# A change to a kernel

A Trainium2 kernel in raw Bass. Each change is traced through the code before it is run; then its result is given, and at the end why.

## The inputs

From the reference program:

~~~python
kernel_name = 'mk_conv_preact_d1_conv_nhwc256_78d74f'
_drawn_inputs = setup_inputs
def setup_inputs(seed: int = 0):
    np.random.seed(seed)
    _w = jnp.asarray
    def _rec_inputs():
        import jax
        import jax.numpy as jnp
        _gk = jax.random.key(seed)
        x = -0.0003929 + 0.9999 * jax.random.normal(jax.random.fold_in(_gk, 1), (1, 256, 256, 256), jnp.float32)
        return x
    x = _rec_inputs()
    def _L0_conv_setup():
        import jax, jax.numpy as jnp
        import numpy as np
        EPS = 1e-05
        def _to_heads(x, B, s, i, h, d):
            return jnp.transpose(x.reshape(B, s, i, h, d), (0, 2, 3, 1, 4))
        key = jax.random.key(seed)
        ks = jax.random.split(key, 8)
        B, s, i, c = (1, 256, 256, 256)
        h, d = (8, 32)
        m = jax.random.normal(ks[0], (B, s, i, c), dtype=jnp.float32)
        msa_mask = jnp.ones((B, s, i), dtype=jnp.float32)
        sc = 1.0 / np.sqrt(c)
        return {'m': m, 'msa_mask': msa_mask, 'ln_w': jnp.ones((c,), jnp.float32), 'ln_b': jnp.zeros((c,), jnp.float32), 'wq': jax.random.normal(ks[1], (h * d, c), jnp.float32) * sc, 'wk': jax.random.normal(ks[2], (h * d, c), jnp.float32) * sc, 'wv': jax.random.normal(ks[3], (h * d, c), jnp.float32) * sc, 'wg': jax.random.normal(ks[4], (h * d, c), jnp.float32) * sc, 'bg': jnp.zeros((h * d,), jnp.float32), 'wo': jax.random.normal(ks[5], (c, h * d), jnp.float32) * sc, 'bo': jnp.zeros((c,), jnp.float32)}
    _L0_conv_all = _L0_conv_setup()
    _L0_conv_in = {k: v for k, v in _L0_conv_all.items() if k in ('msa_mask', 'ln_w', 'ln_b', 'wq', 'wk', 'wv', 'wg', 'bg', 'wo', 'bo', )}
    del _L0_conv_all
    return {
        "x": x,
        "L0_conv_msa_mask": _L0_conv_in["msa_mask"],
        "L0_conv_ln_w": _L0_conv_in["ln_w"],
        "L0_conv_ln_b": _L0_conv_in["ln_b"],
        "L0_conv_wq": _L0_conv_in["wq"],
        "L0_conv_wk": _L0_conv_in["wk"],
        "L0_conv_wv": _L0_conv_in["wv"],
        "L0_conv_wg": _L0_conv_in["wg"],
        "L0_conv_bg": _L0_conv_in["bg"],
        "L0_conv_wo": _L0_conv_in["wo"],
        "L0_conv_bo": _L0_conv_in["bo"],
    }
def setup_inputs(seed=0):
    import zlib
    import numpy as np
    out = dict(_drawn_inputs(seed))
    spreads = {'L0_conv_ln_w': (1.0, 0.2),
     'L0_conv_ln_b': (0.0, 0.1),
     'L0_conv_bg': (0.0, 2.0),
     'L0_conv_bo': (0.0, 0.1)}
    factors = {}
    for name, (base, spread) in spreads.items():
        noise = np.random.default_rng([zlib.crc32(name.encode()), seed]).standard_normal(out[name].shape)
        drawn = base * np.exp(spread * noise) if base else spread * noise
        out[name] = jnp.asarray(drawn.astype(out[name].dtype))
    for name, factor in factors.items():
        out[name] = (out[name] * factor).astype(out[name].dtype)
    return out
~~~

## The kernel

This version passes the check below. Parts that the changes do not touch are left out, as marked.

~~~python
import concourse.bass as bass
from concourse import mybir
import numpy as np
from contextlib import ExitStack
F32 = mybir.dt.float32
F32R = mybir.dt.float32r
ALU = mybir.AluOpType
ACT = mybir.ActivationFunctionType
X = mybir.AxisListType.X
P = 128
HEAD_DIM = 32
GROUPS = 32
GN_EPS = 1e-5
LN_EPS = 1e-5
MASKED = -1e9
STAT_TOKENS = 32
MASK_ROW = 96
SHIFT_ROW = 97
ROWS_MAX = 97
ROWS_ALL = 99
BANK = {("zt", 0): 0, ("zt", 1): 1, ("q", 0): 1, ("q", 1): 0, ("k", 0): 1, ("k", 1): 0, ("v", 0): 1, ("v", 1): 0,
        ("g", 0): 1, ("g", 1): 0, ("out", 0): 1, ("out", 1): 0}
KINDS = ("zt", "q", "k", "v", "g", "out", "m")
PASSES = ((0, 0), (0, 1), (1, 0))
def build_msa(nc, x, mask, ln_w, ln_b, wq, wk, wv, wg, bg, wo, bo, out):
    _, S, I, C = x.shape
    HD = wq.shape[0]
    NQ = S // P
    NC = C // P
    NM = HD // P
    NH = HD // HEAD_DIM
    PAIRS = I // 2
    STAT_TILES = S * I // (P * STAT_TOKENS)
    GC = C // GROUPS
    MT = I // P
    assert (NQ, NC, NM, NH, MT) == (2, 2, 2, 8, 2) and PAIRS % 2 == 0 and PAIRS >= 6
    SCALE = float(HEAD_DIM) ** -0.5
    LAST = 2 * PAIRS - 1
# ... lines 39 to 41 left out
    mask_rows = nc.dram_tensor("mask_rows", [I, S], F32).ap()
    ones_rows = nc.dram_tensor("ones_rows", [P, 32], F32).ap()
    rsum_rows = [nc.dram_tensor(f"rsum_rows{b}", [P, P], F32).ap() for b in range(2)]
    ctx = ExitStack()
    with ctx:
        def sb(name, shape, dt=F32):
            return ctx.enter_context(nc.sbuf_tensor(name, shape, dt))
        def sem(name):
            return ctx.enter_context(nc.semaphore(name))
        ident = sb("ident", [P, P])
        mean_mat = sb("mean_mat", [P, P])
        minus_half = sb("minus_half", [P, 4])
# ... lines 54 to 75 left out
        TILE = STAT_TOKENS * C
        stack_at = nc.sbuf_base
        stack_home = sb("stack_home", [P, 4, NH * 2 * S])
        xs = nc.alloc_sbuf_tensor_at("xs", [P, 2, TILE], F32, offset=stack_at)
        STACK_BYTES = NH * 2 * S * 4
        qs = [nc.alloc_sbuf_tensor_at(f"qs{b}", [P, NH, 2 * S], F32R, offset=stack_at + b * STACK_BYTES) for b in range(2)]
        ks = [nc.alloc_sbuf_tensor_at(f"ks{b}", [P, NH, 2 * S], F32R, offset=stack_at + (2 + b) * STACK_BYTES)
              for b in range(2)]
        probs_at = nc.sbuf_base
        probs_home = sb("probs_home", [P, NM * NQ * 4 * S])
        probs = nc.alloc_sbuf_tensor_at("probs", [P, NM, NQ, 4, S], F32, offset=probs_at)
        w_nat = {n: nc.alloc_sbuf_tensor_at(f"w_nat_{n}", [P, NM, C], F32, offset=probs_at + i * NM * C * 4)
                 for i, n in enumerate("qkvgo")}
        w_tmp = nc.alloc_sbuf_tensor_at("w_tmp", [P, NM, C], F32, offset=probs_at + 5 * NM * C * 4)
        mask_bias = nc.alloc_sbuf_tensor_at("mask_bias", [P, NQ, I], F32, offset=probs_at + 6 * NM * C * 4)
# ... lines 91 to 94 left out
        STAGE_BYTES = NM * 2 * S * 4
        stage = {(n, part): nc.alloc_sbuf_tensor_at(f"stage_{n}{part}", [P, NM, 2 * S], F32R,
                                                    offset=stage_at + (2 * i + part) * STAGE_BYTES)
                 for i, n in enumerate("qk") for part in range(2)}
        gn_stats = nc.alloc_sbuf_tensor_at("gn_stats", [P, GROUPS, STAT_TILES, 6], F32, offset=stage_at)
        mask_t = nc.alloc_sbuf_tensor_at("mask_t", [P, MT, S], F32, offset=stage_at + 3 * STAGE_BYTES)
        key_sums = sb("key_sums", [P, NM, 4, S])
        xt = sb("xt", [P, NQ, 2, C])
        xb = sb("xb", [P, 2, NQ, 2, C])
        xn = sb("xn", [P, NQ * 2, C])
        row_stats = sb("row_stats", [P, NQ * 2, 6])
        row_mv = sb("row_mv", [P, NQ * 2, 2])
        row_rstd = sb("row_rstd", [P, NQ * 2])
        zt = [sb("zt_hi", [P, NC, 2 * S], F32R), sb("zt_lo", [P, NC, 2 * S], F32R)]
        vt = [sb(f"v{b}", [P, 2, NQ, HD]) for b in range(2)]
        gt = [sb(f"gt{b}", [P, NM, 2 * S]) for b in range(2)]
        neg_max = sb("neg_max", [P, NQ, NH])
        shift = sb("shift", [NH, 2, S], F32R)
        rsum = sb("rsum", [P, P])
        rsum_all = sb("rsum_all", [P, 2, NM, S])
        og_raw = sb("og_raw", [P, NM, S])
        og = sb("og", [P, NM, S])
        ogt = [[sb(f"og_hi{b}", [P, NM, S], F32R), sb(f"og_lo{b}", [P, NM, S], F32R)] for b in range(2)]
        psum = ctx.enter_context(nc.psum_tensor("psum", [P, 8, 512], F32))
        st_psum = psum[:, 0:2, :]
        sm_psum = psum[:, 2:4, :]
        o_psum = psum[:, 4, :]
        sum_psum = psum[:, 5, 0:P]
        m_psum = psum[0:NH, 5, P:P + S]
        job_psum = [psum[:, 6, :], psum[:, 7, :]]
        s_const = sem("s_const")
        s_consts_loaded = sem("s_consts_loaded")
        s_weights_loaded = sem("s_weights_loaded")
        s_stat_x = [sem(f"s_stat_x{b}") for b in range(2)]
        s_stat_used = sem("s_stat_used")
        s_dve = sem("s_dve")
        s_pool = sem("s_pool")
        s_w_folded = sem("s_w_folded")
        s_w_transposed = sem("s_w_transposed")
        s_mask_t = sem("s_mask_t")
        s_mask_stored = sem("s_mask_stored")
# ... lines 136 to 141 left out
        s_gn_var = sem("s_gn_var")
        s_setup = sem("s_setup")
        s_x = sem("s_x")
        s_xres = [sem(f"s_xres{b}") for b in range(2)]
        s_stored = [sem(f"s_stored{b}") for b in range(2)]
        s_xb = sem("s_xb")
        s_affine = sem("s_affine")
        s_row_stats_own = sem("s_row_stats_own")
        s_row_stats = sem("s_row_stats")
        s_row_rstd = sem("s_row_rstd")
        s_z = sem("s_z")
        s_filled = {k: sem(f"s_{k}_filled") for k in KINDS}
        s_hi = {k: sem(f"s_{k}_hi") for k in ("zt", "q", "k", "m")}
        s_drained = {k: sem(f"s_{k}_drained") for k in KINDS}
        s_stack = [[sem(f"s_stack{b}_{g}") for g in range(4)] for b in range(2)]
        s_mask_row = [sem(f"s_mask_row{b}") for b in range(2)]
        s_sm = [sem(f"s_sm{h}") for h in range(2)]
        s_max = [sem(f"s_max{h}") for h in range(2)]
        s_shift = sem("s_shift")
        s_shift_row = sem("s_shift_row")
        s_st = sem("s_st")
        s_exp = sem("s_exp")
        s_o = sem("s_o")
        s_sums = sem("s_sums")
        s_key_sums = sem("s_key_sums")
        s_rsum = sem("s_rsum")
        s_rsum_stored = sem("s_rsum_stored")
        s_rsum_loaded = sem("s_rsum_loaded")
        s_og_raw = sem("s_og_raw")
        s_og = sem("s_og")
        s_og_hi = sem("s_og_hi")
        s_og_lo = sem("s_og_lo")
        block = ctx.enter_context(nc.Block())
        def over_pairs(eng, body):
            body(0, 0, 0, True, 9)
            body(1, 0, 1, False, 9)
            with eng.Fori(0, PAIRS // 2 - 3) as u:
                body(2 * u + 2, u + 1, 0, False, 9)
                body(2 * u + 3, u + 1, 1, False, 9)
            body(PAIRS - 4, PAIRS // 2 - 2, 0, False, 3)
            body(PAIRS - 3, PAIRS // 2 - 2, 1, False, 2)
            body(PAIRS - 2, PAIRS // 2 - 1, 0, False, 1)
            body(PAIRS - 1, PAIRS // 2 - 1, 1, False, 0)
        @block.sync
        def _(sp):
# ... lines 187 to 191 left out
            sp.dma_start(bg_col[:, :], bg.rearrange("(m p) -> p m", p=P),
                         allow_slow_non_contiguous=True).then_inc(s_consts_loaded, 16)
            sp.dma_start(mask_bias[:, :, :], mask.rearrange("b (q p) i -> p (b q) i", p=P)).then_inc(s_consts_loaded, 16)
            for b in range(2):
# ... lines 196 to 203 left out
            def load_x(pair):
                sp.dma_start(xt[:, :, :, :], x_cols[:, :, bass.ds(2 * pair, 2), :]).then_inc(s_x, 16)
            def load_residual(pair, half, par):
                sp.dma_start(xb[:, par], x_cols[:, :, bass.ds(2 * pair, 2), :]).then_inc(s_xres[par], 16)
            def store_out(pair, par):
                sp.wait_ge(s_drained["out"], 2 * pair + 2)
                sp.dma_start(out_cols[:, :, bass.ds(2 * pair, 2), :], xb[:, par]).then_inc(s_stored[par], 16)
            def stack_q(pair, par):
                sp.wait_ge(s_drained["q"], 2 * pair + 2)
                for g in range(4):
                    for at, part in enumerate((0, 0, 1)):
                        dst = qs[par][32 * at:32 * at + 32, :, :].rearrange("p (m g) t -> p m g t", g=4)[:, :, g, :]
                        sp.dma_start(dst.bitcast(F32), stage["q", part][32 * g:32 * g + 32, :, :].bitcast(F32))\
                          .then_inc(s_stack[par][g], 16)
            def stack_k(pair, par, blocks):
                sp.wait_ge(s_drained["k"], 2 * pair + 2)
                for g in blocks:
                    for at, part in enumerate((0, 1, 0)):
                        dst = ks[par][32 * at:32 * at + 32, :, :].rearrange("p (m g) t -> p m g t", g=4)[:, :, g, :]
                        sp.dma_start(dst.bitcast(F32), stage["k", part][32 * g:32 * g + 32, :, :].bitcast(F32))\
                          .then_inc(s_stack[par][g], 16)
            def load_mask(pair, par):
                src = mask_rows[bass.ds(2 * pair, 2), :].rearrange("c s -> (c s)").partition_broadcast(NH).unsqueeze(0)
                sp.dma_start(ks[par][MASK_ROW:MASK_ROW + 1, :, :].bitcast(F32), src).then_inc(s_mask_row[par], 16)
            def load_rsum(c, b):
                sp.wait_ge(s_rsum_stored, 16 * (c + 1))
                src = rsum_rows[b].rearrange("(a j) q -> a (j q)", j=2 * NM)
                sp.dma_start(rsum_all[:, b].rearrange("p m s -> p (m s)"),
                             src.unsqueeze(1).to_broadcast([32, 4, NM * S])).then_inc(s_rsum_loaded, 16)
# ... lines 233 to 254 left out
            def body(pair, half, par, first, left):
                if not (isinstance(pair, int) and pair < 2):
                    store_out(pair - 2, par)
                if left >= 1:
                    stack_k(pair + 1, 1 - par, (0,))
                if not first:
                    load_rsum(2 * pair - 1, 1)
                if left >= 1:
                    stack_k(pair + 1, 1 - par, (1, 2, 3))
                sp.wait_ge(s_stored[par], 16 * half + 1)
                load_residual(pair, half, par)
                load_rsum(2 * pair, 0)
                if left >= 4:
                    sp.wait_ge(s_affine, 2 * pair + 7)
                    load_x(pair + 4)
                if left >= 2:
                    sp.wait_ge(s_drained["q"], 2 * pair + 6)
                    load_mask(pair + 2, par)
                    stack_q(pair + 2, par)
            over_pairs(sp, body)
            load_rsum(LAST, 1)
            store_out(PAIRS - 2, 0)
            store_out(PAIRS - 1, 1)
            sp.wait_ge(s_stored[0], 16 * (PAIRS // 2) + 1)
            sp.wait_ge(s_stored[1], 16 * (PAIRS // 2) + 1)
        @block.gpsimd
        def _(pool):
            chain = [0]
            def link(ins):
                chain[0] += 1
                ins.then_inc(s_pool, 1)
                pool.wait_ge(s_pool, chain[0])
            link(nc.gpsimd.memset(ident[:, :], 0.0))
            link(nc.gpsimd.affine_select(out=ident[:, :], in_=ident[:, :], compare_op=ALU.not_equal, fill=1.0,
                                         base=0, pattern=[[-1, P]], channel_multiplier=1))
            nc.gpsimd.memset(mean_mat[:, :], 1.0 / P).then_inc(s_stored[0], 1)
            nc.gpsimd.memset(ln_eps[:, :], LN_EPS).then_inc(s_stored[1], 1)
            nc.gpsimd.memset(ones_col[:, :], 1.0)
            link(nc.gpsimd.memset(pick[:, :, :], 0.0))
            for j in range(4):
                nc.gpsimd.memset(pick[:, j, :].rearrange("p (r k) -> p r k", k=4)[:, :, j:j + 1], 1.0)
            nc.gpsimd.memset(minus_one[:, :], -1.0)
            nc.gpsimd.memset(minus_half[:, :], -0.5).then_inc(s_const, 1)
            pool.wait_ge(s_gn_var, 1)
            link(nc.gpsimd.tensor_scalar(gn_var[:, :], gn_var[:, :], GN_EPS, None, ALU.add))
            nc.gpsimd.tensor_tensor(gn_rstd[:, :], gn_var[:, :],
                                    minus_half[:, 0:1].to_broadcast([P, GROUPS]), ALU.pow).then_inc(s_gn_rstd, 1)
            pool.wait_ge(s_gn_rows, 1)
            def scale_x(pair):
                pool.wait_ge(s_x, 16 * (pair + 1))
                if not (isinstance(pair, int) and pair == 0):
                    pool.wait_ge(s_filled["zt"], 2 * pair)
                rows = gn_scale_row[:, :].unsqueeze(1).to_broadcast([P, NQ * 2, C])
                nc.gpsimd.tensor_tensor(xn[:, :, :], xt[:, :, :, :].rearrange("p q i c -> p (q i) c"), rows, ALU.mult)\
                         .then_inc(s_affine, 1)
            def shift_x(pair):
                pool.wait_ge(s_affine, 2 * pair + 1)
                shifts = gn_shift_row[:, :].unsqueeze(1).to_broadcast([P, NQ * 2, C])
                nc.gpsimd.tensor_tensor(xn[:, :, :], xn[:, :, :], shifts, ALU.add).then_inc(s_affine, 1)
            def affine(pair):
                scale_x(pair)
                shift_x(pair)
            def make_rstd(pair):
                pool.wait_ge(s_row_stats, pair + 1)
                nc.gpsimd.tensor_tensor(row_rstd[:, :], row_mv[:, :, 1], ln_eps[:, :], ALU.add).then_inc(s_row_rstd, 1)
                nc.gpsimd.tensor_tensor(row_minus[:, :], row_mv[:, :, 0], minus_one[:, :], ALU.mult).then_inc(s_row_rstd, 1)
                pool.wait_ge(s_row_rstd, 3 * pair + 2)
                nc.gpsimd.tensor_tensor(row_rstd[:, :], row_rstd[:, :], minus_half[:, :], ALU.pow)\
                         .then_inc(s_row_rstd, 1)
            def make_z(pair):
                for r in range(NQ * 2):
                    last = nc.gpsimd.tensor_scalar(xn[:, r, :], xn[:, r, :], row_minus[:, r:r + 1], row_rstd[:, r:r + 1],
                                                   ALU.add, ALU.mult)
                last.then_inc(s_z, 1)
            def carry_rstd(pair):
                pool.wait_ge(s_row_rstd, 3 * pair + 3)
                nc.gpsimd.tensor_tensor(pool_carrier[:, :], minus_half[:, 0:1], minus_half[:, 0:1], ALU.mult)
            def add_bo(pair, half, par):
                pool.wait_ge(s_xres[par], 16 * (half + 1))
                rows = xb[:, par].rearrange("p q i c -> p (q i) c")
                nc.gpsimd.tensor_tensor(rows, rows, bo_row[:, :].unsqueeze(1).to_broadcast([P, NQ * 2, C]), ALU.add)\
                         .then_inc(s_xb, 1)
            def normalise(c, b):
                if not (isinstance(c, int) and c == 0):
                    pool.wait_ge(s_og_lo, c)
                pool.wait_ge(s_rsum_loaded, 16 * (c + 1))
                pool.wait_ge(s_og_raw, c + 1)
                nc.gpsimd.tensor_tensor(og[:, :, :], og_raw[:, :, :], rsum_all[:, b], ALU.mult).then_inc(s_og, 1)
            def og_lo(c, b):
                pool.wait_ge(s_og_hi, c + 1)
                nc.gpsimd.tensor_tensor(ogt[b][1][:, :, :], og[:, :, :], ogt[b][0][:, :, :].bitcast(F32), ALU.subtract)\
                         .then_inc(s_og_lo, 1)
            def add_keys(c, m):
                pool.wait_ge(s_exp, 4 * c + 2 * m + 2)
                if not (isinstance(c, int) and c == 0):
                    pool.wait_ge(s_sums, c)
                nc.gpsimd.tensor_tensor(key_sums[:, m, :, :], probs[:, m, 0, :, :], probs[:, m, 1, :, :], ALU.add)\
                         .then_inc(s_key_sums, 1)
# ... lines 353 to 358 left out
            def body(pair, half, par, first, left):
                if left >= 2:
                    make_rstd(pair + 2)
                    if first:
                        carry_rstd(pair + 2)
                    else:
                        pool.wait_ge(s_row_rstd, 3 * (pair + 2) + 3)
                if not first:
                    og_lo(2 * pair - 2, 0)
                if left >= 2:
                    make_z(pair + 2)
                add_keys(2 * pair, 0)
                add_keys(2 * pair, 1)
                if not first:
                    normalise(2 * pair - 1, 1)
                    og_lo(2 * pair - 1, 1)
                if left >= 3:
                    scale_x(pair + 3)
                    shift_x(pair + 3)
                add_keys(2 * pair + 1, 0)
                add_keys(2 * pair + 1, 1)
                normalise(2 * pair, 0)
                add_bo(pair, half, par)
# ... lines 382 to 386 left out
        def _(act):
            def drain_hi(kind, number, pair, par):
                psb = job_psum[BANK[kind, number]]
                act.wait_ge(s_filled[kind], 2 * pair + number + 1)
                if kind == "zt":
                    nc.scalar.activation(zt[0][:, number, :], psb, ACT.Copy).then_inc(s_hi["zt"], 1)
                elif kind in ("q", "k"):
                    nc.scalar.activation(stage[kind, 0][:, number, :], psb, ACT.Identity,
                                         bias=bias[kind][:, number:number + 1]).then_inc(s_hi[kind], 1)
                elif kind == "g":
                    if not (isinstance(pair, int) and pair < 2):
                        act.wait_ge(s_og_raw, 2 * pair - 2)
                    nc.scalar.activation(gt[par][:, number, :], psb, ACT.Tanh, bias=bias["g"][:, number:number + 1],
                                         scale=0.5).then_inc(s_drained["g"], 1)
            def exps(c, unit):
                act.wait_ge(s_st, 4 * c + unit + 1)
                if unit == 0 and not (isinstance(c, int) and c == 0):
                    act.wait_ge(s_sums, c)
                    act.wait_ge(s_key_sums, 2 * c)
                nc.scalar.activation(probs[:, unit // 2, unit % 2, :, :].rearrange("p g q -> p (g q)"),
                                     st_psum.rearrange("p b n -> p (b n)"), ACT.Exp).then_inc(s_exp, 1)
            def send_shift(c, col, par):
                for r, made in enumerate((s_hi["m"], s_shift)):
                    act.wait_ge(made, c + 1)
                    dst = qs[par][SHIFT_ROW + r:SHIFT_ROW + r + 1, :, col * S:(col + 1) * S].bitcast(F32)
                    act.dma_start(dst, shift[:, r, :].bitcast(F32)).then_inc(s_shift_row, 16)
            def store_rsum(c, b):
                act.wait_ge(s_rsum, c + 1)
                act.dma_start(rsum_rows[b], rsum[:, :]).then_inc(s_rsum_stored, 16)
            def og_hi(c, b):
                act.wait_ge(s_og, c + 1)
                nc.scalar.activation(ogt[b][0][:, :, :], og[:, :, :], ACT.Copy).then_inc(s_og_hi, 1)
            act.wait_ge(s_setup, 1)
            for kind, number, pair in [("zt", 0, 0), ("zt", 1, 0), ("q", 0, 0), ("q", 1, 0), ("k", 0, 0), ("k", 1, 0),
                                       ("g", 0, 0), ("g", 1, 0)]:
                drain_hi(kind, number, pair, 0)
            send_shift(0, 0, 0)
            for kind, number in [("zt", 0), ("zt", 1), ("q", 0), ("q", 1), ("k", 0), ("k", 1)]:
                if (kind, number) in (("q", 0), ("k", 0)):
                    for g in range(4):
                        act.wait_ge(s_stack[0][g], 96)
                drain_hi(kind, number, 1, 1)
            def body(pair, half, par, first, left):
                c = 2 * pair
                exps(c, 0)
                if not first:
                    og_hi(c - 2, 0)
                exps(c, 1)
                if not first:
                    store_rsum(c - 1, 1)
                exps(c, 2)
                if left >= 1:
                    drain_hi("g", 0, pair + 1, 1 - par)
                exps(c, 3)
                if left >= 1:
                    drain_hi("g", 1, pair + 1, 1 - par)
                send_shift(c + 1, 1, par)
                if not first:
                    og_hi(c - 1, 1)
                c = 2 * pair + 1
                if left >= 2:
                    drain_hi("zt", 0, pair + 2, par)
                exps(c, 0)
                if left >= 2:
                    drain_hi("zt", 1, pair + 2, par)
                store_rsum(c - 1, 0)
                exps(c, 1)
                if left >= 2:
                    drain_hi("q", 0, pair + 2, par)
                exps(c, 2)
                if left >= 2:
                    drain_hi("q", 1, pair + 2, par)
                exps(c, 3)
                if left >= 2:
                    drain_hi("k", 0, pair + 2, par)
                if left >= 1:
                    send_shift(c + 1, 0, 1 - par)
                if left >= 2:
                    drain_hi("k", 1, pair + 2, par)
# ... lines 466 to 470 left out
        def _(dve):
            chain = [0]
            def link(ins):
                chain[0] += 1
                ins.then_inc(s_dve, 1)
                dve.wait_ge(s_dve, chain[0])
# ... lines 477 to 486 left out
            link(nc.vector.tensor_tensor(bias["g"][:, :], bias["g"][:, :], bg_col[:, :], ALU.add))
            link(nc.vector.tensor_scalar(bias["g"][:, :], bias["g"][:, :], 0.5, None, ALU.mult))
            link(nc.vector.tensor_scalar(w_nat["o"][:, :, :], w_nat["o"][:, :, :], 0.5, None, ALU.mult))
            link(nc.vector.tensor_scalar(keep[:, :, :], mask_bias[:, :, :], 0.0, None, ALU.is_gt))
            nc.vector.tensor_scalar(mask_bias[:, :, :], keep[:, :, :], -MASKED, MASKED, ALU.mult, ALU.add).then_inc(s_w_folded, 1)
            for n, name in enumerate("qkvgo"):
                dve.wait_ge(s_w_transposed, n + 1)
                ps = psum[:, n, :].rearrange("p (k n) -> p k n", k=NC)
                link(nc.vector.tensor_copy(w_tmp[:, :, :], ps))
                link(nc.vector.tensor_copy(w_hi[name][:, :, :], w_tmp[:, :, :]))
                link(nc.vector.tensor_tensor(w_lo[name][:, :, :], w_tmp[:, :, :], w_hi[name][:, :, :].bitcast(F32), ALU.subtract))
            dve.wait_ge(s_w_transposed, 6)
            nc.vector.tensor_copy(mask_t[:, :, :], psum[:, 5, 0:MT * S].rearrange("p (a s) -> p a s", a=MT)).then_inc(s_mask_t, 1)
            dve.wait_ge(s_w_transposed, 7)
            nc.vector.tensor_copy(bv_row[:, :], psum[:, 6, 0:HD])
            def stat_tile(b, j, h):
                dve.wait_ge(s_stat_x[b], 16 * (h + 1))
                for g in range(GROUPS):
                    src = xs[:, b, :].rearrange("p (n c) -> p n c", c=C)[:, :, g * GC:(g + 1) * GC]
                    dst = gn_stats[:, g, bass.ds(j, 1), :].rearrange("p a s -> p (a s)")
                    last = nc.vector.bn_stats(dst, src)
                last.then_inc(s_stat_used, 1)
# ... lines 509 to 515 left out
            dve.wait_ge(s_gn_summed, 1)
            link(nc.vector.tensor_copy(gn_mean[:, :], psum[:, 6, 0:GROUPS]))
            link(nc.vector.tensor_tensor(gn_dev[:, :], gn_part[:, :, 0], gn_mean[:, :], ALU.subtract))
            link(nc.vector.tensor_tensor(gn_dev[:, :], gn_dev[:, :], gn_dev[:, :], ALU.mult))
            nc.vector.tensor_tensor(gn_dev[:, :], gn_dev[:, :], gn_part[:, :, 1], ALU.add).then_inc(s_gn_partial, 1)
            dve.wait_ge(s_gn_summed, 2)
            nc.vector.tensor_copy(gn_var[:, :], psum[:, 7, 0:GROUPS]).then_inc(s_gn_var, 1)
            dve.wait_ge(s_gn_rstd, 1)
            link(nc.vector.tensor_tensor(gn_shift[:, :], gn_mean[:, :], gn_rstd[:, :], ALU.mult))
            link(nc.vector.tensor_scalar(gn_shift[:, :], gn_shift[:, :], -1.0, None, ALU.mult))
            link(nc.vector.tensor_copy(gn_scale_row[:, :].rearrange("p (g c) -> p g c", c=GC),
                                       gn_rstd[:, :].unsqueeze(2).to_broadcast([P, GROUPS, GC])))
            link(nc.vector.tensor_copy(gn_shift_row[:, :].rearrange("p (g c) -> p g c", c=GC),
                                       gn_shift[:, :].unsqueeze(2).to_broadcast([P, GROUPS, GC])))
            nc.vector.memset(row_rstd[:, 0:1], 0.0).then_inc(s_gn_rows, 1)
            nc.vector.memset(row_mv[:, 0, 0:1], 0.0).then_inc(s_setup, 1)
            def row_statistics(pair):
                dve.wait_ge(s_affine, 2 * pair + 2)
                for r in range(NQ * 2):
                    last = nc.vector.bn_stats(row_stats[:, r, :], xn[:, r, :])
                last.then_inc(s_row_stats_own, 1)
            def row_aggregate(pair):
                dve.wait_ge(s_row_stats_own, pair + 1)
                nc.vector.memset(wait_carrier[:, :], 0.0)
                for r in range(NQ * 2):
                    last = nc.vector.bn_aggr(row_mv[:, r, :], row_stats[:, r, :])
                last.then_inc(s_row_stats, 1)
            def maxes(c, unit):
                for h in range(2):
                    dve.wait_ge(s_sm[h], 4 * c + unit + 1)
                    nc.vector.tensor_reduce(neg_max[:, :, unit + 4 * h], sm_psum[:, h, :].rearrange("p (q k) -> p q k", q=NQ),
                                            X, ALU.max, negate=True).then_inc(s_max[h], 1)
            def split_shift(c):
                dve.wait_ge(s_filled["m"], c + 1)
                if not (isinstance(c, int) and c == 0):
                    dve.wait_ge(s_shift_row, 32 * c)
                nc.vector.tensor_copy(shift[:, 0, :], m_psum).then_inc(s_hi["m"], 1)
                dve.wait_ge(s_hi["m"], c + 1)
                nc.vector.tensor_tensor(shift[:, 1, :], m_psum, shift[:, 0, :].bitcast(F32), ALU.subtract)\
                         .then_inc(s_shift, 1)
            def drain(kind, number, pair, par):
                psb = job_psum[BANK[kind, number]]
                if kind == "zt":
                    dve.wait_ge(s_hi["zt"], 2 * pair + number + 1)
                    nc.vector.tensor_tensor(zt[1][:, number, :], psb, zt[0][:, number, :].bitcast(F32), ALU.subtract)\
                             .then_inc(s_drained["zt"], 1)
                elif kind in ("q", "k"):
                    dve.wait_ge(s_hi[kind], 2 * pair + number + 1)
                    nc.vector.scalar_tensor_tensor(stage[kind, 1][:, number, :], psb, bias[kind][:, number:number + 1],
                                                   stage[kind, 0][:, number, :].bitcast(F32), ALU.add, ALU.subtract)\
                             .then_inc(s_drained[kind], 1)
                elif kind == "v":
                    dve.wait_ge(s_filled["v"], 2 * pair + number + 1)
                    nc.vector.tensor_tensor(vt[par][:, number, :, :], psb.rearrange("p (t d) -> p t d", t=NQ),
                                            bv_row[:, :].unsqueeze(1).to_broadcast([P, NQ, HD]), ALU.add)\
                             .then_inc(s_drained["v"], 1)
                elif kind == "out":
                    dve.wait_ge(s_filled["out"], 2 * pair + number + 1)
                    dve.wait_ge(s_xb, pair + 1)
                    for q in range(NQ):
                        dst = xb[:, par, q, number, :]
                        mask_col = keep[:, q, bass.ds(2 * pair + number, 1)]
                        last = nc.vector.scalar_tensor_tensor(dst, psb[:, q * C:(q + 1) * C], mask_col, dst,
                                                              ALU.mult, ALU.add)
                    last.then_inc(s_drained["out"], 1)
            def reciprocal(c):
                dve.wait_ge(s_sums, c + 1)
                if not (isinstance(c, int) and c == 0):
                    dve.wait_ge(s_rsum_stored, 16 * c)
                nc.vector.reciprocal(rsum[:, :], sum_psum).then_inc(s_rsum, 1)
            def gate(c, col, pair, par):
                dve.wait_ge(s_drained["g"], 2 * pair + 2)
                dve.wait_ge(s_o, c + 1)
                if not (isinstance(c, int) and c == 0):
                    dve.wait_ge(s_og, c)
                nc.vector.scalar_tensor_tensor(og_raw[:, :, :], gt[par][:, :, col * S:(col + 1) * S], 1.0,
                                               o_psum.rearrange("p (m q) -> p m q", m=NM), ALU.add, ALU.mult)\
                         .then_inc(s_og_raw, 1)
            for pair in range(2):
                row_statistics(pair)
                row_aggregate(pair)
            for kind, number in [("zt", 0), ("zt", 1), ("q", 0), ("q", 1), ("k", 0), ("k", 1), ("v", 0), ("v", 1)]:
                if (kind, number) == ("k", 0):
                    dve.wait_ge(s_mask_stored, 16)
# ... lines 600 to 607 left out
            def body(pair, half, par, first, left):
                c = 2 * pair
                maxes(c + 1, 0)
                if left >= 1:
                    if not first:
                        drain("k", 1, pair + 1, 1 - par)
                    drain("v", 0, pair + 1, 1 - par)
                maxes(c + 1, 1)
                if not first:
                    reciprocal(c - 1)
                maxes(c + 1, 2)
                if left >= 1:
                    drain("v", 1, pair + 1, 1 - par)
                if not first:
                    gate(c - 1, 1, pair - 1, 1 - par)
                maxes(c + 1, 3)
                split_shift(c + 1)
                if not first:
                    drain("out", 0, pair - 1, 1 - par)
                c = 2 * pair + 1
                reciprocal(c - 1)
                if left >= 2:
                    drain("zt", 0, pair + 2, par)
                if left >= 1:
                    maxes(c + 1, 0)
                if left >= 2:
                    drain("zt", 1, pair + 2, par)
                if left >= 1:
                    maxes(c + 1, 1)
                if not first:
                    drain("out", 1, pair - 1, 1 - par)
                if left >= 1:
                    maxes(c + 1, 2)
                if left >= 2:
                    drain("q", 0, pair + 2, par)
                if left >= 1:
                    maxes(c + 1, 3)
                gate(c - 1, 0, pair, par)
                if left >= 1:
                    split_shift(c + 1)
                if left >= 2:
                    drain("q", 1, pair + 2, par)
                    drain("k", 0, pair + 2, par)
                if left >= 3:
                    row_statistics(pair + 3)
                    row_aggregate(pair + 3)
# ... lines 654 to 659 left out
        def _(pe):
            pe.wait_ge(s_const, 1)
            pe.wait_ge(s_w_folded, 1)
            for n, name in enumerate("qkvgo"):
                for k in range(NC):
# ... lines 665 to 676 left out
            last.then_inc(s_w_transposed, 1)
            pe.wait_ge(s_gn_partial, 1)
            nc.tensor.matmul(psum[:, 6, 0:GROUPS], mean_mat[:, :], gn_part[:, :, 0], start=True, stop=True)\
                     .then_inc(s_gn_summed, 1)
            pe.wait_ge(s_gn_partial, 2)
            nc.tensor.matmul(psum[:, 7, 0:GROUPS], mean_mat[:, :], gn_dev[:, :], start=True, stop=True)\
                     .then_inc(s_gn_summed, 1)
            held = {}
            def run_job(kind, number, pair, dp, par):
                at = pair + dp
                bank = BANK[kind, number]
                if bank in held:
                    k0, n0, d0 = held[bank]
                    pe.wait_ge(s_drained[k0], 2 * (pair + d0) + n0 + 1)
                held[bank] = (kind, number, dp)
                ps = job_psum[bank]
                if kind == "zt":
                    pe.wait_ge(s_z, at + 1)
                    for i in range(2):
                        for q in range(NQ):
                            last = nc.tensor.transpose(ps[:, i * S + q * P:i * S + (q + 1) * P],
                                                       xn[:, 2 * q + i, number * P:(number + 1) * P], ident[:, :])
                elif kind in ("q", "k", "g"):
                    pe.wait_ge(s_drained["zt"], 2 * at + 2)
                    n = 0
                    for c in range(NC):
                        for a, b in PASSES:
                            w = (w_hi, w_lo)[a][kind]
                            last = nc.tensor.matmul(ps, w[:, c, number * P:(number + 1) * P], zt[b][:, c, :],
                                                    start=(n == 0), stop=(n == 5))
                            n += 1
                elif kind == "v":
                    pe.wait_ge(s_drained["zt"], 2 * at + 2)
                    for q in range(NQ):
                        n = 0
                        for c in range(NC):
                            for a, b in PASSES:
                                w = (w_hi, w_lo)[b]["v"]
                                lhs = zt[a][:, c, number * S + q * P:number * S + (q + 1) * P]
                                last = nc.tensor.matmul(ps[:, q * HD:(q + 1) * HD], lhs, w[:, c, :],
                                                        start=(n == 0), stop=(n == 5))
                                n += 1
                elif kind == "out":
                    pe.wait_ge(s_og_lo, 2 * at + number + 1)
                    for q in range(NQ):
                        n = 0
                        for m in range(NM):
                            for a, b in PASSES:
                                w = (w_hi, w_lo)[b]["o"]
                                last = nc.tensor.matmul(ps[:, q * C:(q + 1) * C], ogt[number][a][:, m, q * P:(q + 1) * P],
                                                        w[:, m, :], start=(n == 0), stop=(n == 5))
                                n += 1
                last.then_inc(s_filled[kind], 1)
            def run_shift(c):
                pe.wait_ge(s_max[0], 4 * c + 4)
                pe.wait_ge(s_max[1], 4 * c + 4)
                if not (isinstance(c, int) and c < 2):
                    pe.wait_ge(s_rsum, c - 1)
                for q in range(NQ):
                    last = nc.tensor.transpose(m_psum[:, q * P:(q + 1) * P], neg_max[:, q, :], ident[:, :])
                last.then_inc(s_filled["m"], 1)
            def run_sm(c, col, half, par, unit):
                if col == 0:
                    for g in ((0,), (1, 2, 3), (), ())[unit]:
                        pe.wait_ge(s_stack[par][g], 96 * (half + 1))
                    if unit == 0:
                        pe.wait_ge(s_mask_row[par], 16 * (half + 1))
                for h in range(2):
                    head = unit + 4 * h
                    if not (isinstance(c, int) and c == 0 and unit == 0):
                        pe.wait_ge(s_max[h], 4 * c + unit)
                    for q in range(NQ):
                        last = nc.tensor.matmul(sm_psum[:, h, q * S:(q + 1) * S],
                                                qs[par][0:ROWS_MAX, head, col * S + q * P:col * S + (q + 1) * P],
                                                ks[par][0:ROWS_MAX, head, col * S:(col + 1) * S], start=True, stop=True)
                    last.then_inc(s_sm[h], 1)
            def run_st(c, col, par, unit):
                m, k = unit // 2, unit % 2
                if not (isinstance(c, int) and c == 0 and unit == 0):
                    pe.wait_ge(s_exp, 4 * c + unit)
                if unit == 0:
                    pe.wait_ge(s_shift_row, 32 * (c + 1))
                for g in range(4):
                    last = nc.tensor.matmul(st_psum[:, g // 2, (g % 2) * S:(g % 2 + 1) * S],
                                            ks[par][0:ROWS_ALL, 4 * m + g, col * S + k * P:col * S + (k + 1) * P],
                                            qs[par][0:ROWS_ALL, 4 * m + g, col * S:(col + 1) * S], start=True, stop=True)
                last.then_inc(s_st, 1)
            def run_weighted(c, col, pair, par):
                if not (isinstance(c, int) and c == 0):
                    pe.wait_ge(s_og_raw, c)
                pe.wait_ge(s_exp, 4 * c + 4)
                pe.wait_ge(s_drained["v"], 2 * pair + col + 1)
                for m in range(NM):
                    for k in range(NQ):
                        for g in range(4):
                            h = m * P + g * HEAD_DIM
                            last = nc.tensor.matmul(o_psum[32 * g:32 * g + 32, m * S:(m + 1) * S],
                                                    vt[par][:, col, k, h:h + HEAD_DIM], probs[:, m, k, g, :],
                                                    start=(k == 0), stop=(k == 1))
                last.then_inc(s_o, 1)
            def run_sums(c, more):
                if not (isinstance(c, int) and c == 0):
                    pe.wait_ge(s_rsum, c)
                if more:
                    pe.wait_ge(s_shift, c + 2)
                for m in range(NM):
                    pe.wait_ge(s_key_sums, 2 * c + m + 1)
                    for q in range(NQ):
                        for g in range(4):
                            last = nc.tensor.matmul(sum_psum[32 * g:32 * g + 32, :], pick[:, 2 * m + q, :],
                                                    key_sums[:, m, g, q * P:(q + 1) * P],
                                                    start=(m == 0 and q == 0), stop=(m == 1 and q == 1))
                last.then_inc(s_sums, 1)
            for kind, number in [("zt", 0), ("zt", 1), ("q", 0), ("q", 1), ("k", 0), ("k", 1),
                                 ("v", 0), ("v", 1), ("g", 0), ("g", 1)]:
                run_job(kind, number, 0, 0, 0)
            for unit in range(4):
                run_sm(0, 0, 0, 0, unit)
            run_shift(0)
            for kind, number in [("zt", 0), ("zt", 1), ("q", 0), ("q", 1), ("k", 0), ("k", 1)]:
                run_job(kind, number, 0, 1, 0)
            def body(pair, half, par, first, left):
                c = 2 * pair
                for unit, (kind, number) in enumerate([("v", 0), ("v", 1), ("g", 0), ("g", 1)]):
                    run_sm(c + 1, 1, half, par, unit)
                    run_st(c, 0, par, unit)
                    if left >= 1:
                        run_job(kind, number, pair, 1, par)
                run_shift(c + 1)
                if not first:
                    run_job("out", 0, pair, -1, par)
                run_weighted(c, 0, pair, par)
                run_sums(c, True)
                c = 2 * pair + 1
                next_half = half if par == 0 else half + 1
                if left >= 2:
                    run_job("zt", 0, pair, 2, par)
                    run_job("zt", 1, pair, 2, par)
                run_st(c, 1, par, 0)
                if left >= 1:
                    run_sm(c + 1, 0, next_half, 1 - par, 0)
                if not first:
                    run_job("out", 1, pair, -1, par)
                run_st(c, 1, par, 1)
                if left >= 1:
                    run_sm(c + 1, 0, next_half, 1 - par, 1)
                if left >= 2:
                    run_job("q", 0, pair, 2, par)
                if left >= 1:
                    run_sm(c + 1, 0, next_half, 1 - par, 2)
                run_st(c, 1, par, 2)
                if left >= 2:
                    run_job("q", 1, pair, 2, par)
                if left >= 1:
                    run_sm(c + 1, 0, next_half, 1 - par, 3)
                run_st(c, 1, par, 3)
                if left >= 2:
                    run_job("k", 0, pair, 2, par)
                if left >= 1:
                    run_shift(c + 1)
                run_weighted(c, 1, pair, par)
                run_sums(c, left >= 1)
                if left >= 2:
                    run_job("k", 1, pair, 2, par)
                for b, (k0, n0, d0) in list(held.items()):
                    held[b] = (k0, n0, d0 - 1)
            over_pairs(pe, body)
            run_job("out", 0, PAIRS, -1, 0)
            run_job("out", 1, PAIRS, -1, 0)
_INS = ["x", "L0_conv_msa_mask", "L0_conv_ln_w", "L0_conv_ln_b", "L0_conv_wq", "L0_conv_wk", "L0_conv_wv",
        "L0_conv_wg", "L0_conv_bg", "L0_conv_wo", "L0_conv_bo"]
def kernel(**inputs):
    import numpy as _np
    import concourse.bacc as _bacc
# ... lines 851 to 854 left out
    for name in _INS:
        a = _np.ascontiguousarray(inputs[name])
        arrays[f"in_{name}_dram"] = a
        args.append(nc.dram_tensor(f"in_{name}_dram", a.shape, _mybir.dt.from_np(a.dtype), kind="ExternalInput").ap())
    shape = arrays["in_x_dram"].shape
    args.append(nc.dram_tensor("out_0_dram", shape, _mybir.dt.float32, kind="ExternalOutput").ap())
# ... lines 861 to 864 left out
~~~

## The check

Each version is built for the chip and then run in the instruction-level simulator with its race detector on. The run must end, and the outputs must be finite and agree with the reference within bounds. A version can fail by a data race, a semaphore race, a deadlock, NaN or inf, wrong values, a read of memory that it has not written, or a refusal by the build. The simulator fills memory that was never written with NaN and refuses most reads of bytes that still belong to an earlier tile. The race detector takes semaphore waits and drains, with what follows from them, as order. Queue order serves between TensorE's matmuls and transposes, except in the row-tile case below; on another engine it does not order a compute instruction's write after an earlier compute instruction's read, whatever the distance. It also counts as data races, when nothing orders them, two engines on one PSUM bank and 32-partition quadrant, reads included; two matmuls from different row tiles of one tiling mode into one bank and quadrant; and two Pool instructions in which different Q7 cores both read or both write the same 16 partitions, the cores being counted from each operand's start partition. A wait on an engine's compute instruction covers its earlier compute instructions. Most reads of SBUF or PSUM bytes last written under another tensor's name are refused, padding included.

## Change 1, to the kernel above

~~~diff
--- before.py
+++ after.py
@@ -14,13 +14,14 @@
 LN_EPS = 1e-5
 MASKED = -1e9
 STAT_TOKENS = 32
+SQUARE = 32
 MASK_ROW = 96
 SHIFT_ROW = 97
 ROWS_MAX = 97
 ROWS_ALL = 99
 BANK = {("zt", 0): 0, ("zt", 1): 1, ("q", 0): 1, ("q", 1): 0, ("k", 0): 1, ("k", 1): 0, ("v", 0): 1, ("v", 1): 0,
         ("g", 0): 1, ("g", 1): 0, ("out", 0): 1, ("out", 1): 0}
-KINDS = ("zt", "q", "k", "v", "g", "out", "m")
+KINDS = ("zt", "q", "k", "v", "g", "out")
 PASSES = ((0, 0), (0, 1), (1, 0))
 def build_msa(nc, x, mask, ln_w, ln_b, wq, wk, wv, wg, bg, wo, bo, out):
     _, S, I, C = x.shape
@@ -108,7 +109,8 @@
         zt = [sb("zt_hi", [P, NC, 2 * S], F32R), sb("zt_lo", [P, NC, 2 * S], F32R)]
         vt = [sb(f"v{b}", [P, 2, NQ, HD]) for b in range(2)]
         gt = [sb(f"gt{b}", [P, NM, 2 * S]) for b in range(2)]
-        neg_max = sb("neg_max", [P, NQ, NH])
+        neg_max = sb("neg_max", [P, NQ, SQUARE])
+        shift_rows = sb("shift_rows", [SQUARE, S])
         shift = sb("shift", [NH, 2, S], F32R)
         rsum = sb("rsum", [P, P])
         rsum_all = sb("rsum_all", [P, 2, NM, S])
@@ -120,7 +122,6 @@
         sm_psum = psum[:, 2:4, :]
         o_psum = psum[:, 4, :]
         sum_psum = psum[:, 5, 0:P]
-        m_psum = psum[0:NH, 5, P:P + S]
         job_psum = [psum[:, 6, :], psum[:, 7, :]]
         s_const = sem("s_const")
         s_consts_loaded = sem("s_consts_loaded")
@@ -151,12 +152,13 @@
         s_row_rstd = sem("s_row_rstd")
         s_z = sem("s_z")
         s_filled = {k: sem(f"s_{k}_filled") for k in KINDS}
-        s_hi = {k: sem(f"s_{k}_hi") for k in ("zt", "q", "k", "m")}
+        s_hi = {k: sem(f"s_{k}_hi") for k in ("zt", "q", "k", "shift")}
         s_drained = {k: sem(f"s_{k}_drained") for k in KINDS}
         s_stack = [[sem(f"s_stack{b}_{g}") for g in range(4)] for b in range(2)]
         s_mask_row = [sem(f"s_mask_row{b}") for b in range(2)]
         s_sm = [sem(f"s_sm{h}") for h in range(2)]
         s_max = [sem(f"s_max{h}") for h in range(2)]
+        s_shift_turned = sem("s_shift_turned")
         s_shift = sem("s_shift")
         s_shift_row = sem("s_shift_row")
         s_st = sem("s_st")
@@ -268,7 +270,7 @@
                     sp.wait_ge(s_affine, 2 * pair + 7)
                     load_x(pair + 4)
                 if left >= 2:
-                    sp.wait_ge(s_drained["q"], 2 * pair + 6)
+                    sp.wait_ge(s_st, 8 * pair + 8)
                     load_mask(pair + 2, par)
                     stack_q(pair + 2, par)
             over_pairs(sp, body)
@@ -406,7 +408,7 @@
                 nc.scalar.activation(probs[:, unit // 2, unit % 2, :, :].rearrange("p g q -> p (g q)"),
                                      st_psum.rearrange("p b n -> p (b n)"), ACT.Exp).then_inc(s_exp, 1)
             def send_shift(c, col, par):
-                for r, made in enumerate((s_hi["m"], s_shift)):
+                for r, made in enumerate((s_hi["shift"], s_shift)):
                     act.wait_ge(made, c + 1)
                     dst = qs[par][SHIFT_ROW + r:SHIFT_ROW + r + 1, :, col * S:(col + 1) * S].bitcast(F32)
                     act.dma_start(dst, shift[:, r, :].bitcast(F32)).then_inc(s_shift_row, 16)
@@ -528,6 +530,7 @@
             link(nc.vector.tensor_copy(gn_shift_row[:, :].rearrange("p (g c) -> p g c", c=GC),
                                        gn_shift[:, :].unsqueeze(2).to_broadcast([P, GROUPS, GC])))
             nc.vector.memset(row_rstd[:, 0:1], 0.0).then_inc(s_gn_rows, 1)
+            link(nc.vector.memset(neg_max[:, :, :], 0.0))
             nc.vector.memset(row_mv[:, 0, 0:1], 0.0).then_inc(s_setup, 1)
             def row_statistics(pair):
                 dve.wait_ge(s_affine, 2 * pair + 2)
@@ -546,12 +549,18 @@
                     nc.vector.tensor_reduce(neg_max[:, :, unit + 4 * h], sm_psum[:, h, :].rearrange("p (q k) -> p q k", q=NQ),
                                             X, ALU.max, negate=True).then_inc(s_max[h], 1)
             def split_shift(c):
-                dve.wait_ge(s_filled["m"], c + 1)
+                for h in range(2):
+                    dve.wait_ge(s_max[h], 4 * c + 4)
+                for b in range(P // SQUARE):
+                    last = nc.vector.transpose(shift_rows[:, :].rearrange("h (q b t) -> h b q t", q=NQ, t=SQUARE)[:, b, :, :],
+                                               neg_max[SQUARE * b:SQUARE * (b + 1), :, :])
+                last.then_inc(s_shift_turned, 1)
                 if not (isinstance(c, int) and c == 0):
                     dve.wait_ge(s_shift_row, 32 * c)
-                nc.vector.tensor_copy(shift[:, 0, :], m_psum).then_inc(s_hi["m"], 1)
-                dve.wait_ge(s_hi["m"], c + 1)
-                nc.vector.tensor_tensor(shift[:, 1, :], m_psum, shift[:, 0, :].bitcast(F32), ALU.subtract)\
+                dve.wait_ge(s_shift_turned, c + 1)
+                nc.vector.tensor_copy(shift[:, 0, :], shift_rows[0:NH, :]).then_inc(s_hi["shift"], 1)
+                dve.wait_ge(s_hi["shift"], c + 1)
+                nc.vector.tensor_tensor(shift[:, 1, :], shift_rows[0:NH, :], shift[:, 0, :].bitcast(F32), ALU.subtract)\
                          .then_inc(s_shift, 1)
             def drain(kind, number, pair, par):
                 psb = job_psum[BANK[kind, number]]
@@ -727,14 +736,6 @@
                                                         w[:, m, :], start=(n == 0), stop=(n == 5))
                                 n += 1
                 last.then_inc(s_filled[kind], 1)
-            def run_shift(c):
-                pe.wait_ge(s_max[0], 4 * c + 4)
-                pe.wait_ge(s_max[1], 4 * c + 4)
-                if not (isinstance(c, int) and c < 2):
-                    pe.wait_ge(s_rsum, c - 1)
-                for q in range(NQ):
-                    last = nc.tensor.transpose(m_psum[:, q * P:(q + 1) * P], neg_max[:, q, :], ident[:, :])
-                last.then_inc(s_filled["m"], 1)
             def run_sm(c, col, half, par, unit):
                 if col == 0:
                     for g in ((0,), (1, 2, 3), (), ())[unit]:
@@ -774,11 +775,9 @@
                                                     vt[par][:, col, k, h:h + HEAD_DIM], probs[:, m, k, g, :],
                                                     start=(k == 0), stop=(k == 1))
                 last.then_inc(s_o, 1)
-            def run_sums(c, more):
+            def run_sums(c):
                 if not (isinstance(c, int) and c == 0):
                     pe.wait_ge(s_rsum, c)
-                if more:
-                    pe.wait_ge(s_shift, c + 2)
                 for m in range(NM):
                     pe.wait_ge(s_key_sums, 2 * c + m + 1)
                     for q in range(NQ):
@@ -792,7 +791,6 @@
                 run_job(kind, number, 0, 0, 0)
             for unit in range(4):
                 run_sm(0, 0, 0, 0, unit)
-            run_shift(0)
             for kind, number in [("zt", 0), ("zt", 1), ("q", 0), ("q", 1), ("k", 0), ("k", 1)]:
                 run_job(kind, number, 0, 1, 0)
             def body(pair, half, par, first, left):
@@ -802,11 +800,10 @@
                     run_st(c, 0, par, unit)
                     if left >= 1:
                         run_job(kind, number, pair, 1, par)
-                run_shift(c + 1)
                 if not first:
                     run_job("out", 0, pair, -1, par)
                 run_weighted(c, 0, pair, par)
-                run_sums(c, True)
+                run_sums(c)
                 c = 2 * pair + 1
                 next_half = half if par == 0 else half + 1
                 if left >= 2:
@@ -832,10 +829,8 @@
                 run_st(c, 1, par, 3)
                 if left >= 2:
                     run_job("k", 0, pair, 2, par)
-                if left >= 1:
-                    run_shift(c + 1)
                 run_weighted(c, 1, pair, par)
-                run_sums(c, left >= 1)
+                run_sums(c)
                 if left >= 2:
                     run_job("k", 1, pair, 2, par)
                 for b, (k0, n0, d0) in list(held.items()):
~~~

### Trace

1. The diff, hunk by hunk.
   - Constant `SQUARE = 32`; `"m"` leaves `KINDS`, so `s_filled` and `s_drained` lose their m entries.
   - `neg_max` grows from [128,2,8] to [128,2,32]; new SBUF `shift_rows` [32,256]; `m_psum` (bank 5) goes.
   - `s_hi["shift"]` replaces `s_hi["m"]`; new `s_shift_turned`.
   - SP waits on `s_st` at 8·pair+8 instead of `s_drained["q"]` at 2·pair+6, before `load_mask` and `stack_q`.
   - `send_shift` waits on the renamed semaphore.
   - A linked memset of `neg_max` in the Vector setup.
   - `split_shift` makes four Vector transposes, then splits from `shift_rows`.
   - `run_shift` and its calls go; `run_sums` loses its `s_shift` wait.

2. Names. The printed users of `m_psum`, `s_filled["m"]`, `run_shift` and `more` are all changed. `ident` still serves the zt transposes. Growth is 192+1024 bytes per partition; the total cannot be formed because allocations are left out, and the growth is small. The semaphore count falls by two and rises by one.

3. Does the transpose put values where the old one did? Formerly, row h, column q·128+p held `neg_max[p,q,h]`. For b=3, the input is partitions 96..127, free size 2·32. The output view `"h (q b t) -> h b q t"` at b=3 is [32,2,32], columns 96..127 and 224..255. The Trainium skill's Vector page says the engine transposes independent 32×32 blocks. Block q gives `shift_rows[h, q·128+96+t] = neg_max[96+t, q, h]`. That is the old layout. Input and output are SBUF fp32, both dims are multiples of 32, and partition starts are 0/32/64/96 and 0. Only one tensor input exists, so no two-input quadrant hazard arises. Does any page restrict this transpose to bf16? The skill states no such limit for the Vector path; the 2-byte rule is the DMA path's.

4. First write of every transposed byte. Columns 8..31 of `neg_max` are set only by `link(nc.vector.memset(neg_max[:, :, :], 0.0))`, whose wait holds later Vector work. Columns 0..7 come from `maxes`, `unit + 4*h` with unit 0..3 and h 0..1. All 32 are written. `shift_rows` is fully written by four transposes, 64 columns each over 32 partitions; rows 0..7 are read under the same name.

5. Read after write on the Vector queue. `split_shift(c)` waits `s_max[0]` and `s_max[1]` at 4c+4. For c=0 this is 4 each, for c=1 it is 8, for the last c=LAST it is 4·LAST+4. `maxes(c,3)` issues exactly those increments before `split_shift(c)` in `body`; the prologue's call is left out. The copy waits `s_shift_turned` at c+1, incremented by the fourth transpose, which covers the first three.

6. Write after read of `neg_max`. Can `maxes(c+1,0)` overwrite while a transpose reads? The `s_shift_turned` wait precedes the copy, and therefore precedes the next maxes. It cannot.

7. Write after read of `shift_rows`. The transposes of c+1 stand before the `s_shift_row` wait, so could they overtake the subtract of c, which nothing on Vector waits for by `s_shift`? The subtract was issued before `maxes(c+1,0..3)`. The transposes wait on `s_max` at 4(c+1)+4, whose last incrementer comes after the subtract, and a wait on a compute instruction covers earlier compute instructions of that engine. For c=0: subtract 0, maxes 1/0..1/3, wait 8, transposes. Ordered.

8. `shift` itself. `dve.wait_ge(s_shift_row, 32 * c)` still precedes the copy, so both DMA rows of c−1 have landed and been read. The subtract reads `shift[:,0]` after `s_hi["shift"]` reaches c+1. Its two SBUF inputs both start at partition 0.

9. SP's new wait. `run_st` increments once per unit, four per column: after columns 0..2·pair+1 the count is 4(2·pair+2)=8·pair+8. Pair 0 gives 8, pair 1 gives 16, and the last with left≥2 is pair PAIRS−3. All stationary and moving reads of `qs[par]` and `ks[par]` for that pair have ended, including `run_sm`, which was queued earlier. Is the staged q ready? `stack_q(pair+2)` itself waits `s_drained["q"]` at 2(pair+2)+2 = 2·pair+6. The mask load needs only the buffer free. The old wait relied on Vector's passage through `s_filled["m"]` to cover unit 3; the new number names it directly.

10. Semaphore races around SP. `s_stack[par][g]` gets 96 per pair; the next stack_q increment follows `s_st` 8·pair+8, later than PE's wait at 96(half+1). The same holds for `s_mask_row`.

11. Other orders that `run_shift` supplied. Shift rows of `qs`: `send_shift(c+1)` issues after `exps(c,3)`, which waits `s_st` 4c+4; older reads of those rows precede it, and PE has passed its `s_shift_row` wait for c. Stage parts: `drain_hi("q",0)` waits `s_filled["q"]`, and that job follows `run_sm` units 0 and 1, which between them waited all four stacks; Vector's part 1 follows `s_hi`. `stack_k(pair+1)` waits for the k,1 drain, whose PE job comes after every `run_st` of pair−1. `zt` is overwritten only after the next zt job is filled, queued after v and g. `vt` is overwritten after `s_filled["v"]`, behind `run_weighted` of pair−1. Nothing is found loose.

12. Bank 5. The removed `s_shift` wait kept PE off the bank while Vector read `m_psum`; that read is gone. Now sums write and `reciprocal` reads: PE waits `s_rsum` at c before sums c, Vector waits `s_sums` at c+1. For c=0 the setup read of bank 5 precedes maxes that PE has already waited on. Each 32-row group starts with its own cleared bits at m=0,q=0 and accumulates with nothing between.

13. Score banks 2 and 3: `run_sm` still waits `s_max[h]` at 4c+unit; unit 0 of c+1 waits 4c+4, the count `run_shift` also asked for.

14. Can it hang? SP at body(pair) waits for the last `run_st` of the pair. That needs `run_sm` of pair+1, whose `stack_k(pair+1)` was issued earlier in the same SP body and whose q and mask came in the previous body or the prologue. It also needs `s_exp` and `send_shift(2·pair+1)`, which follows maxes of that column and no later SP work. `exps(2·pair+1,0)` needs `s_sums` 2·pair+1, and those sums wait `s_rsum` 2·pair, whose reciprocal needs its own column's sums and the ACT store of the preceding column. The old wait already needed this same progress. With left 1 and 0 the SP branch is skipped. Vector waits on its own `s_max` only after issuing the increments. No cycle.

15. Weighing: the riskiest new access is the early overwrite of `shift_rows`, closed by `dve.wait_ge(s_max[h], 4 * c + 4)`. Next is the mask and q overwrite, closed by `s_st` at 8·pair+8. Values match the old layout. What remains is some doubt about the build's acceptance of the multi-dimensional transpose and the unseen prologue. The forecast is a pass.

Verdict before the run: it passes the check (chance of passing: 86 in 100).

### Result

The version passed the check. It also gave the right result on a Trainium2 chip.

## Why change 1 passed

A near version failed with a data race:

~~~text
RaceCondition: Single-core race (core 0)
WRITE(ks0_52) without proper synchronization with prior op READ(ks0_52) which is PE instruction #293, but this WRITE is only synchronized with PE instructions through #292. The current op is SDMA packets on HWDGE queue of SP (qSPDynamicHW) engines 0,1,2,3,4,5,6,7 (#89 on engine 0).
Prior Instruction I-3488 :  PE Matmult wait:S[s_exp]>=7 out=[dt.float32@psum_set:[[4096, 128], [1, 256]]] in=[dt.float32r@qs0_50_set+2304:[[4096, 99], [1, 256]], dt.float32r@ks0_52_set+2432:[[4096, 99], [1, 128]]] start_tensor_calc=True stop_tensor_calc=True tile_size=(128, 128) tile_position=(0, 0) 
[cut]
~~~

From that version to this one:

~~~diff
--- before.py
+++ after.py
@@ -271,5 +271,5 @@
                     load_x(pair + 4)
                 if left >= 2:
-                    sp.wait_ge(s_drained["q"], 2 * pair + 6)
+                    sp.wait_ge(s_st, 8 * pair + 8)
                     load_mask(pair + 2, par)
                     stack_q(pair + 2, par)
~~~

The place most easily broken is the reuse of `ks[par]` and `qs[par]` by SP for pair+2. `sp.wait_ge(s_st, 8 * pair + 8)` keeps it right: `run_st` increments `s_st` four times per column, so for pair 0 the value 8 covers column 1, unit 3.

The near version waited on `s_drained["q"]` at `2 * pair + 6`. Its message names a PE read of `ks0` with `wait:S[s_exp]>=7`, which is `run_st` with c=1 and unit=3 (4·1+3). The offset 2432 = 4·512+256+128 gives head 4, column 1, k=1, g=0. The write is an SP DMA to `ks0`, likely `load_mask(2, 0)`; eight engines fit its `partition_broadcast(NH)`.

The q,1 job is queued on PE before that unit, so its drain says nothing about unit 3. Before the change, Vector reached that drain only after the `s_filled["m"]` wait of `split_shift(c + 1)`, met by `run_shift(c + 1)`, queued behind unit 3. The new `split_shift` waits on `s_max`, which reaches only the `run_sm` units, also queued earlier. The rule comes from the check: a wait on an engine's compute instruction covers its earlier compute instructions, not later ones.

The trace in hindsight. The forecast was right. Step 9 decided it: it counts 8·pair+8, and says the old wait "relied on Vector's passage through `s_filled["m"]` to cover unit 3", which the near version's message confirms. Step 10 names only the next `stack_q` increment of `s_stack`; the later `stack_k` increments stand behind it in SP's order. The result settles the doubts left in step 15: the build accepts the multi-dimensional Vector transpose, and the prologue holds. Steps 2, 5 and 9 leaned in part on left-out allocations and prologue calls. The chip run also gave the right result.

To carry over. When a change removes an engine's instruction and its semaphore, list every buffer reuse whose wait reached the last reader only through that instruction. Then check, for each such reader that is a compute instruction, that each remaining wait counts, or reaches through a chain of waits, a compute instruction or an explicit drain queued at or after that reader on the reader's engine.
